# A change to a kernel

A Trainium2 kernel in Tile. Each change is traced through the code before it is run; then its result is given, and at the end why.

## The inputs

The reference program's inputs, by name, type and shape:

~~~text
x: float32 [4, 256, 56, 56]
L0_conv_w1: float32 [32, 256]
L0_conv_b1: float32 [32]
L0_conv_w2: float32 [32, 256]
L0_conv_b2: float32 [32]
L0_conv_w3: float32 [256, 256]
L0_conv_b3: float32 [256]
L0_conv_wp: float32 [2, 2]
L0_conv_bp: float32 [2]
L0_conv_bn1_g: float32 [34]
L0_conv_bn1_b: float32 [34]
L0_conv_bn1_m: float32 [34]
L0_conv_bn1_v: float32 [34]
L0_conv_cw1: float32 [32, 34]
L0_conv_bn2_g: float32 [32]
L0_conv_bn2_b: float32 [32]
L0_conv_bn2_m: float32 [32]
L0_conv_bn2_v: float32 [32]
L0_conv_cw2: float32 [32, 32]
L0_conv_cb2: float32 [32]
L1_attn_qkv_w: float32 [768, 256]
L1_attn_qkv_b: float32 [768]
L1_attn_proj_w: float32 [256, 256]
L1_attn_proj_b: float32 [256]
L1_ffn_attention_mask: float32 [8, 1, 1, 4096]
L1_ffn_wr: float32 [256, 1]
L1_ffn_br: float32 [1]
L1_ffn_w1: float32 [256, 1024]
L1_ffn_b1: float32 [1024]
L1_ffn_w2: float32 [1024, 256]
L1_ffn_b2: float32 [256]
~~~

## The kernel

This version passes the check below. Parts that the changes do not touch are left out, as marked.

~~~python
from contextlib import ExitStack
import concourse.bass as bass
import concourse.tile as tile
from concourse import mybir
from concourse._compat import with_exitstack
F32 = mybir.dt.float32
BF16 = mybir.dt.bfloat16
AF = mybir.ActivationFunctionType
ALU = mybir.AluOpType
AX = mybir.AxisListType
PSUM = bass.MemoryType.PSUM
DRAM = bass.MemoryType.DRAM
P = 128
NB = 4
C = 256
H = W = 56
HW = H * W
KS = 7
PAD = 3
KK = KS * KS
WP = W + 2 * PAD
REL = 32
SH = 8
BN_EPS = GN_EPS = 1e-5
LN_EPS = 1e-5
NH = 8
DH = 32
SCALE = DH**-0.5
# ... lines 29 to 31 left out
CH = 8 * W
NCH = HW // CH
NT = (HW + P - 1) // P
# ... lines 35 to 41 left out
COL = {name: i for i, name in enumerate(COLS)}
def view(t, offset, dims):
    return bass.AP(t.tensor, t.offset + offset, [list(t.ap[0])] + [list(d) for d in dims])
# ... lines 45 to 53 left out
ROW, COLUMN = 0, 1
SLOTS = (
# ... lines 56 to 61 left out
RB = 4
# ... lines 63 to 66 left out
def conv_layer(ctx: ExitStack, tc: tile.TileContext, d, xs: bass.AP):
    nc = tc.nc
    x = d["x"]
    const = ctx.enter_context(tc.tile_pool(name="conv_const", bufs=1))
    dram = ctx.enter_context(tc.tile_pool(name="conv_dram", bufs=1, space=DRAM))
# ... lines 72 to 93 left out
    same = const.tile([P, P], F32, name="same")
    nc.scalar.dma_start(same, d["same"])
    eps = const.tile([P, 1], F32, name="eps")
    nc.vector.memset(eps, GN_EPS)
    col = lambda name: par[:, COL[name] : COL[name] + 1]
# ... lines 99 to 105 left out
    prp = ctx.enter_context(tc.tile_pool(name="pre_psum", bufs=1, space=PSUM))
    with tc.tile_pool(name="pos", bufs=1) as pp:
# ... lines 108 to 112 left out
        for i in range(0, PLANE, CH):
# ... lines 114 to 118 left out
            pt = pp.tile([2, CH], F32, tag="pt", name=f"pt{i}", bufs=3)
# ... lines 120 to 124 left out
        for j in range(2):
# ... lines 126 to 129 left out
            for t, (ki, kj, way, taps) in enumerate(SLOTS):
                src = ppd[j, ki : ki + 1, kj : kj + 1]
# ... lines 132 to 141 left out
        nc.scalar.activation(cen, cen, AF.Relu, bias=tp1, scale=sp1)
# ... lines 143 to 148 left out
    sp = ctx.enter_context(tc.tile_pool(name="pre_small", bufs=2))
    stp = ctx.enter_context(tc.tile_pool(name="stag", bufs=1))
    ap = ctx.enter_context(tc.tile_pool(name="a12", bufs=3))
    x3p = ctx.enter_context(tc.tile_pool(name="x3", bufs=2))
# ... lines 153 to 157 left out
    mm = ctx.enter_context(tc.tile_pool(name="mm", bufs=2, space=PSUM))
    accp = ctx.enter_context(tc.tile_pool(name="acc", bufs=2, space=PSUM))
    zp = ctx.enter_context(tc.tile_pool(name="z", bufs=1, space=PSUM))
    ve, te, se, sy = (
        InOrder(tc, e) for e in (nc.vector, nc.tensor, nc.scalar, nc.sync)
    )
    blocks = [(n, b) for n in range(NB) for b in range(H // RB)]
    held = {}
    def statistics(n):
        xv = x[n].rearrange("(c p) f -> p c f", p=P)
        st = sp.tile([P, 2, NCH, 6], F32, tag="st", name=f"st{n}")
# ... lines 169 to 188 left out
        rs = sp.tile([P, 2], F32, tag="rs", name=f"rs{n}")
# ... lines 190 to 194 left out
    def planes(n, q):
        gm, rs = held["norm", n]
        f = slice(q * CH, (q + 1) * CH)
        at = f"{n}_{q}"
# ... lines 199 to 206 left out
        pt = prp.tile([P, 512], F32, tag="pre", name=f"p12_{at}")
# ... lines 208 to 219 left out
        for g in range(2):
            pt = prp.tile([P, 512], F32, tag="pre", name=f"p3_{at}_{g}")
# ... lines 222 to 232 left out
        rows = stag[:, :2].rearrange("p a h w -> p (a h) w")
# ... lines 234 to 237 left out
        for _ in range(3):
# ... lines 239 to 247 left out
        for of, to in places:
# ... lines 249 to 255 left out
    def shifted(n, b, c, w, which):
        for way, t, rows in ((COLUMN, c, RB + 2 * PAD), (ROW, w, RB)):
            for g in range(4):
                off = b * RB * WP + (g * WP if way == ROW else g)
# ... lines 260 to 269 left out
    def load_values(k):
        n, b = blocks[k]
        xc = x3p.tile([P, SH, RB + 2 * PAD, WP], F32, tag="xc", name=f"xc_{k}")
# ... lines 273 to 281 left out
    def load_relation(k):
# ... lines 283 to 287 left out
        src = a1d[n, :, b * FB4 : (b + 1) * FB4]
# ... lines 289 to 293 left out
    def relation(k):
# ... lines 295 to 298 left out
        for i, (a, z) in enumerate(GROUPS):
            m = z - a
            ki, kj, way, taps = SLOTS[a]
            pn = taps * REL
            pos = yp.tile([8, 4, FB4], F32, tag="pos", name=f"pos_{k}_{i}")
            sy.dma_start(pos[:, :m], posd[:, a:z, b * FB4 : (b + 1) * FB4])
            first = patch(ac, aw, a, 0)
# ... lines 306 to 318 left out
            p1 = mm.tile([P, 4, 256], F32, tag="mm", name=f"p1_{k}_{i}")
# ... lines 320 to 328 left out
            p2 = mm.tile([P, 4, 256], F32, tag="mm", name=f"p2_{k}_{i}")
# ... lines 330 to 334 left out
    def softmax(k):
# ... lines 336 to 351 left out
        for a, e in ((0, 7), (7, 10), (10, 13)):
            pn = SLOTS[a][3] * REL
# ... lines 354 to 360 left out
        for t in range(NS):
            pn = SLOTS[t][3] * REL
            te.matmul(
                z[:, 0, :FB4], same[:pn], lg[:pn, t], start=t == 0, stop=t == NS - 1,
                skip_group_check=True,
# ... lines 366 to 372 left out
    def values(k):
        xc, xw, xr = held["x", k]
        lg = held.pop(("lg", k))
        acc = accp.tile([P, 512], F32, tag="acc", name=f"acc_{k}")
        held["acc", k] = acc
        def add(t, pn, pr):
            for j in range(4):
                te.matmul(
                    acc[j * REL : (j + 1) * REL, : 2 * FB4], same[:pn, :REL],
                    pr[:pn, 2 * j : 2 * j + 2], start=t == 0, stop=t == NS - 1,
                    skip_group_check=True,
                )
        last = None
        for t in range(NS):
            pn = SLOTS[t][3] * REL
# ... lines 388 to 395 left out
            if last:
                add(*last)
            last = t, pn, pr
            yield
        add(*last)
    def finish(k):
        n, b = blocks[k]
        f = slice(b * FB4, (b + 1) * FB4)
        _, _, xr = held.pop(("x", k))
        acc, rz = held.pop(("acc", k)), held.pop(("rz", k))
        yield
        o = smp.tile([P, 2, FB4], F32, tag="o", name=f"o_{k}")
        ve.tensor_tensor(
            o, acc[:, : 2 * FB4].rearrange("p (s f) -> p s f", s=2),
            rz.unsqueeze(1).to_broadcast([P, 2, FB4]), ALU.mult,
        )
        nc.gpsimd.tensor_tensor(xr, xr, o, ALU.add)
        for _ in range(3):
            yield
        for j in range(4):
            sy.dma_start(quarters(xs, n, j)[:, :, f], xr[j * REL : (j + 1) * REL])
    def whole(steps):
        for _ in steps:
            pass
    whole(statistics(0))
    for q in range(NCH):
        whole(planes(0, q))
    nk = len(blocks)
    for k in range(-2, nk + 1):
# ... lines 425 to 430 left out
        steps = []
        for at, make in ((k, values), (k + 1, softmax), (k + 2, relation), (k - 1, finish)):
            if 0 <= at < nk:
                steps.append(make(at))
        n, b = divmod(k, H // RB)
        if 0 <= k < nk and n + 1 < NB:
            if b == 0:
                steps.append(statistics(n + 1))
            elif b <= NCH:
                steps.append(planes(n + 1, b - 1))
        while steps:
            steps = [s for s in steps if next(s, held) is not held]
class InOrder:
    def __init__(self, tc, engine):
        self.tc, self.engine = tc, engine
    def __getattr__(self, name):
        of = getattr(self.engine, name)
        return lambda *a, **k: self.tc.keep_in_program_order(of(*a, **k))
def layer_norm(nc, ps, pool, mean_w, eps, src, dst, n, width, at):
    p = ps.tile([P, 2, 512], F32, tag="mm", name=f"ln_p_{at}")
    for c in range(2):
        nc.tensor.matmul(p[:, 0, :n], mean_w, src[:, c], start=c == 0, stop=c == 1)
    xc = pool.tile([P, 2, width], F32, tag="ln_xc", name=f"ln_xc_{at}")
    nc.vector.tensor_tensor(
        xc[:, :, :n], src, p[:, 0:1, :n].to_broadcast([P, 2, n]), ALU.subtract
    )
    nc.scalar.activation(dst, xc[:, :, :n], AF.Square)
    for c in range(2):
        nc.tensor.matmul(p[:, 1, :n], mean_w, dst[:, c], start=c == 0, stop=c == 1)
    rs = pool.tile([P, 1, width], F32, tag="ln_rs", name=f"ln_rs_{at}")
    nc.scalar.activation(rs[:, 0, :n], p[:, 1, :n], AF.Sqrt, bias=eps)
    nc.vector.reciprocal(rs[:, 0, :n], rs[:, 0, :n])
    nc.vector.tensor_tensor(
        dst, xc[:, :, :n], rs[:, :, :n].to_broadcast([P, 2, n]), ALU.mult
    )
NP = DH * (DH - 1) // 2
NF = 512
FB = NF // P
LS = 2 * DH + 1
@with_exitstack
# ... lines 471 to 476 stand in the diff
    kp = ctx.enter_context(tc.tile_pool(name="k", bufs=2))
# ... lines 478 to 492 stand in the diff
    ident = const.tile([P, P], F32, name="aident")
    nc.sync.dma_start(ident, d["ident"])
    pairs = const.tile([P, NF], F32, name="pairs")
    nc.sync.dma_start(pairs, d["pairs"])
    pair_to = const.tile([P, FB + 1, P], F32, name="pair_to")
# ... lines 498 to 504 stand in the diff
    mean_w = const.tile([P, P], F32, name="amean")
    nc.vector.memset(mean_w, 1.0 / C)
    eps = const.tile([P, 1], F32, name="aeps")
    nc.vector.memset(eps, LN_EPS)
    NKV = 4
    vts, lss = [], []
    for i in range(NKV):
        v = const.tile([P, 2, 3, DH], F32, name=f"v{i}")
        nc.gpsimd.memset(v[:, :, 1], 1.0)
        ls = const.tile([P, 4, LS], F32, name=f"ls{i}")
        nc.gpsimd.memset(ls[:, :, 2 * DH :], 1.0)
# ... lines 516 to 733 stand in the diff
    const = ctx.enter_context(tc.tile_pool(name="ffn_const", bufs=1))
    tp = ctx.enter_context(tc.tile_pool(name="ft", bufs=2))
    up = ctx.enter_context(tc.tile_pool(name="u", bufs=2))
    rp = ctx.enter_context(tc.tile_pool(name="rank", bufs=2))
    lnp = ctx.enter_context(tc.tile_pool(name="ffn_ln", bufs=2))
    hp = ctx.enter_context(tc.tile_pool(name="h", bufs=2))
    cp = ctx.enter_context(tc.tile_pool(name="cmp", bufs=4))
    mm = ctx.enter_context(tc.tile_pool(name="ffn_mm", bufs=2, space=PSUM))
    ps1 = ctx.enter_context(tc.tile_pool(name="ffn_ps1", bufs=2, space=PSUM))
    ps2 = ctx.enter_context(tc.tile_pool(name="ffn_ps2", bufs=1, space=PSUM))
    par = const.tile([P, len(COLS)], F32, name="fpar")
    nc.sync.dma_start(par, d["par"])
    col = lambda name: par[:, COL[name] : COL[name] + 1]
    w1 = const.tile([P, 2, FF], F32, name="fw1")
    nc.sync.dma_start(w1, d["ffn_w1"].rearrange("(c p) o -> p c o", p=P))
    w2 = const.tile([P, FF // P, C], F32, name="fw2")
    nc.sync.dma_start(w2, d["ffn_w2"].rearrange("(c p) o -> p c o", p=P))
    ident = const.tile([P, P], F32, name="fident")
    nc.sync.dma_start(ident, d["ident"])
    later = const.tile([P, P], F32, name="later")
    nc.sync.dma_start(later, d["later"])
    mean_w = const.tile([P, P], F32, name="fmean")
    nc.vector.memset(mean_w, 1.0 / C)
    eps = const.tile([P, 1], F32, name="feps")
    nc.vector.memset(eps, LN_EPS)
    ones = const.tile([P, P], BF16, name="ones")
    nc.vector.memset(ones, 1.0)
    wr = const.tile([P, 2, P], F32, name="wr")
    for c in range(2):
        nc.vector.tensor_copy(wr[:, c], col(f"wr_{c}").to_broadcast([P, P]))
    full = HW // P
    for b in range(NB):
        t = tp.tile([P, 2, HW], F32, tag="t", name=f"ft{b}")
        u = up.tile([P, 2, HW], F32, tag="u", name=f"u{b}")
        wrow = rp.tile([P, HW], F32, tag="wrow", name=f"wrow{b}")
        for q in range(NCH):
            f = slice(q * CH, (q + 1) * CH)
            nc.sync.dma_start(t[:, :, f], ts[b, :, f].rearrange("(c p) f -> p c f", p=P))
        for q in range(NCH):
            f = slice(q * CH, (q + 1) * CH)
            at = f"f{b}_{q}"
            layer_norm(nc, mm, lnp, mean_w, eps, t[:, :, f], u[:, :, f], CH, CH, at)
# ... lines 776 to 778 left out
            nc.scalar.activation(wrow[:, f], p[:, :CH], AF.Identity, bias=col("br"))
            nc.gpsimd.tensor_tensor(t[:, :, f], t[:, :, f], u[:, :, f], ALU.add)
        wcol = rp.tile([P, NT], F32, tag="wcol", name=f"wcol{b}")
        for m in range(0, full, 8):
            e = min(full, m + 8)
            diag = rp.tile([P, 8, P], F32, tag="diag", name=f"diag{b}_{m}", bufs=1)
            nc.vector.tensor_tensor(
                diag[:, : e - m], wrow[:, m * P : e * P].rearrange("p (t f) -> p t f", f=P),
                ident.unsqueeze(1).to_broadcast([P, e - m, P]), ALU.mult,
            )
            nc.vector.tensor_reduce(wcol[:, m:e], diag[:, : e - m], AX.X, ALU.add)
        if full < NT:
            n = HW - full * P
            last = rp.tile([P, 8, P], F32, tag="diag", name=f"last{b}", bufs=1)
            nc.vector.tensor_tensor(
                last[:n, 0, :n], wrow[:n, full * P :], ident[:n, :n], ALU.mult
            )
            nc.vector.tensor_reduce(wcol[:n, full:], last[:n, 0, :n], AX.X, ALU.add)
        for q in range(NCH):
            f0, f1 = q * CH, (q + 1) * CH
            at = f"{b}_{q}"
            pr = ps1.tile([P, 512], F32, tag="ps1", name=f"pr_{at}")
            for m in range(NT):
                m0 = m * P
                mn = min(P, HW - m0)
                before = cp.tile([P, CH], BF16, tag="cmp", name=f"cmp_{at}_{m}")
                wj = wcol[:mn, m : m + 1]
                a, z = min(max(m0, f0), f1), min(max(m0 + mn, f0), f1)
                if f0 < a:
                    nc.vector.tensor_scalar(
                        before[:mn, : a - f0], wrow[:mn, f0:a], wj, None, ALU.is_lt
                    )
                if z < f1:
                    nc.vector.tensor_scalar(
                        before[:mn, z - f0 :], wrow[:mn, z:f1], wj, None, ALU.is_le
                    )
                if a < z:
                    eq = cp.tile([P, P], BF16, tag="eq", name=f"eq_{at}_{m}")
                    nc.vector.scalar_tensor_tensor(
                        eq[:mn, : z - a], wrow[:mn, a:z], wj, later[:mn, a - m0 : z - m0],
                        ALU.is_le, ALU.mult,
                    )
                    nc.vector.scalar_tensor_tensor(
                        before[:mn, a - f0 : z - f0], wrow[:mn, a:z], wj, eq[:mn, : z - a],
                        ALU.is_lt, ALU.max,
                    )
                nc.tensor.matmul(
                    pr[:, :CH], ones[:mn], before[:mn], start=m == 0, stop=m == NT - 1
                )
            mw = cp.tile([P, CH], F32, tag="mw", name=f"mw_{at}", bufs=2)
            nc.vector.scalar_tensor_tensor(
                mw, pr[:, :CH], float(TOPK), wrow[:, f0:f1], ALU.is_lt, ALU.mult
            )
            h = hp.tile([P, FF // P, CH], F32, tag="h", name=f"h_{at}")
            for k in range(0, FF // P, 2):
                p = mm.tile([P, 2, 512], F32, tag="mm", name=f"ph_{at}_{k}")
                for i in range(2):
# ... lines 836 to 840 left out
                    nc.scalar.activation(
                        h[:, k + i], p[:, i, :CH], AF.Gelu_apprx_tanh, bias=col(f"fb1_{k + i}")
# ... lines 843 to 845 left out
            for c in range(2):
# ... lines 847 to 849 left out
                        start=k == 0, stop=k == FF // P - 1,
                    )
                nc.vector.scalar_tensor_tensor(
                    y[:, c], p[:, c, :CH], col(f"fb2_{c}"), mw, ALU.add, ALU.mult
                )
            nc.vector.tensor_tensor(y, y, t[:, :, f0:f1], ALU.add)
            nc.sync.dma_start(out[b, :, f0:f1].rearrange("(c p) f -> p c f", p=P), y)
def tile_hybrid(tc: tile.TileContext, d, out: bass.AP):
    with tc.tile_pool(name="scratch", bufs=1, space=DRAM) as dram:
        xs = dram.tile([NB, C, HW], F32, name="xs")
        ts = dram.tile([NB, C, HW], F32, name="ts")
        conv_layer(tc, d, xs)
        attn_layer(tc, d, xs, ts)
        ffn_layer(tc, d, ts, out)
def pair_constants():
    import numpy as np
    i, j = np.triu_indices(DH, 1)
    n = np.arange(NP)
    eye = np.eye(DH, dtype=np.float32)
    pairs = np.zeros((DH, NF), np.float32)
    pairs[i, n] = pairs[j, n] = 1
    to_sq = np.zeros((NF, DH), np.float32)
    to_sq[n, i] = to_sq[n, j] = -0.5
    pair_to = np.zeros((FB + 1, P, P), np.float32)
    pair_to[:FB] = np.tile(to_sq.reshape(FB, P, DH), (1, 1, 4))
    pair_to[FB] = 0.5 * np.eye(P, dtype=np.float32)
    rest_to = np.zeros((LS, NF + 2 * P), np.float32)
    rest_to[:DH, :NF] = -0.5 * pairs
    rest_to[2 * DH, NP] = CSHIFT * CSHIFT
    rest_to[:DH, NF : NF + P] = np.tile(0.5 + DH / 2 * eye, (1, 4))
# ... lines 880 to 886 stand in the diff
        "pair_to": pair_to.transpose(1, 0, 2),
        "rest_to": rest_to,
        "unit": unit,
        "own": own,
    }
def layouts(inputs):
    import numpy as np
    f = lambda k: np.asarray(inputs[k])
    c = lambda k: f(f"L0_conv_{k}")
    rep = lambda a: np.tile(a, NB)
    cols = {}
    for k in "gbmv":
        cols[f"bn1_{k}"] = rep(c(f"bn1_{k}")[:REL])
        cols[f"bn2_{k}"] = rep(c(f"bn2_{k}"))
    cols["b1"], cols["b2"], cols["cb2"] = rep(c("b1")), rep(c("b2")), rep(c("cb2"))
    def halves(name, a, n=2):
        for i in range(n):
            cols[f"{name}_{i}"] = a[i * P : (i + 1) * P]
    halves("b3", c("b3").reshape(REL, SH).T.reshape(-1))
    halves("q", f("L1_attn_qkv_b")[:C])
    halves("k", f("L1_attn_qkv_b")[C : 2 * C])
    halves("pb", f("L1_attn_proj_b"))
    halves("fb1", f("L1_ffn_b1"), 8)
    halves("fb2", f("L1_ffn_b2"))
    cols["br"] = np.tile(f("L1_ffn_br"), P)
    halves("wr", f("L1_ffn_wr")[:, 0])
    def diag(w):
        out = np.zeros((P, P), np.float32)
        for n in range(NB):
            out[n * REL : (n + 1) * REL, n * REL : (n + 1) * REL] = w.T
        return out
    def reflected(n):
        lin = np.linspace(-1.0, 1.0, n, dtype=np.float32)
        return np.pad(lin, PAD, mode="reflect")
    g = np.arange(P) // (C // 32)
    cw1 = c("cw1")
    return {
        "x": f("x").reshape(NB, C, HW),
        "par": np.stack([cols[k] for k in COLS], axis=1),
        "par_pos": np.repeat(
            np.stack([c(f"bn1_{k}")[REL:] for k in "gbmv"], axis=1), 4 * NS, axis=0
        ),
        "ident": np.eye(P, dtype=np.float32),
        "turn": np.stack([np.roll(np.eye(P, dtype=np.float32), r, axis=0) for r in (64, 32)], 1),
        "same": np.tile(np.eye(REL, dtype=np.float32), (4, 4)),
        "gavg": (g[:, None] == g[None, :]).astype(np.float32) / np.float32(C // 32),
        "later": (np.arange(P)[None, :] > np.arange(P)[:, None]).astype(np.float32),
        "loc": np.stack(
            [
                np.broadcast_to(reflected(W)[None, :], (WP, WP)),
                np.broadcast_to(reflected(H)[:, None], (WP, WP)),
            ]
        ).reshape(2, WP * WP),
        "wpT": c("wp").T,
        "bp": c("bp")[:, None],
        "w12T": np.concatenate([c("w1"), c("w2")]).T,
        "w3T": c("w3").reshape(REL, SH, C).transpose(1, 0, 2).reshape(C, C).T,
        "cw1_diag": diag(cw1[:, :REL]),
        "cw1_pos": np.einsum("gh,oj->gjho", np.eye(4), cw1[:, REL:]).reshape(8, P)
        .astype(np.float32),
        "cw2_diag": diag(c("cw2")),
# ... lines 948 to 954 stand in the diff
def kernel(**inputs):
    import numpy as np
    import concourse.bacc as bacc
    from concourse.bass_utils import run_bass_kernel_spmd
    nc = bacc.Bacc("TRN2", target_bir_lowering=False, num_devices=1)
    arrays, d = {}, {}
    for name, a in layouts(inputs).items():
        a = np.ascontiguousarray(a)
        arrays[f"in_{name}"] = a
        d[name] = nc.dram_tensor(
            f"in_{name}", a.shape, mybir.dt.from_np(a.dtype), kind="ExternalInput"
        ).ap()
    out = nc.dram_tensor("out", (NB, C, HW), F32, kind="ExternalOutput").ap()
    with tile.TileContext(nc) as tc:
        tile_hybrid(tc, d, out)
    r = run_bass_kernel_spmd(nc, [arrays], core_ids=[0])
    return r.results[0]["out"].reshape(NB, C, H, W)
~~~

## The check

Each version is built for the chip and then run in the instruction-level simulator with its race detector on. The run must end, and the outputs must be finite and agree with the reference within bounds. A version can fail by a data race, a semaphore race, a deadlock, NaN or inf, wrong values, a read of memory that it has not written, or a refusal by the build. The simulator fills memory that was never written with NaN and refuses most reads of bytes that still belong to an earlier tile. Tile gives a tile its slot at its first write; tiles of one tag take their slots in the order in which the code first writes them, while other ready work may be reordered; a deadlock over slots is found when the kernel is built. The race detector takes semaphore waits and drains, with what follows from them, as order. Queue order serves between TensorE's matmuls and transposes, except in the row-tile case below; on another engine it does not order a compute instruction's write after an earlier compute instruction's read, whatever the distance. It also counts as data races, when nothing orders them, two engines on one PSUM bank and 32-partition quadrant, reads included; two matmuls from different row tiles of one tiling mode into one bank and quadrant; and two Pool instructions in which different Q7 cores both read or both write the same 16 partitions, the cores being counted from each operand's start partition. A wait on an engine's compute instruction covers its earlier compute instructions. Most reads of SBUF or PSUM bytes last written under another tensor's name are refused, padding included.

## Change 1, to the kernel above

~~~diff
--- before.py
+++ after.py
@@ -471,6 +471,7 @@
 def attn_layer(ctx: ExitStack, tc: tile.TileContext, d, xs: bass.AP, ts: bass.AP):
     nc = tc.nc
     const = ctx.enter_context(tc.tile_pool(name="attn_const", bufs=1))
+    dram = ctx.enter_context(tc.tile_pool(name="attn_dram", bufs=3, space=DRAM))
     tp = ctx.enter_context(tc.tile_pool(name="t", bufs=3))
     xnp = ctx.enter_context(tc.tile_pool(name="xn", bufs=2))
     lnp = ctx.enter_context(tc.tile_pool(name="attn_ln", bufs=2))
@@ -478,15 +479,20 @@
     php = ctx.enter_context(tc.tile_pool(name="phi", bufs=4))
     cp = ctx.enter_context(tc.tile_pool(name="coef", bufs=2))
     stp = ctx.enter_context(tc.tile_pool(name="sums", bufs=1))
+    qp = ctx.enter_context(tc.tile_pool(name="q", bufs=2))
     outp = ctx.enter_context(tc.tile_pool(name="attn_out", bufs=2))
     mm = ctx.enter_context(tc.tile_pool(name="attn_mm", bufs=2, space=PSUM))
-    accp = ctx.enter_context(tc.tile_pool(name="attn_acc", bufs=2, space=PSUM))
+    accp = ctx.enter_context(tc.tile_pool(name="attn_acc", bufs=1, space=PSUM))
+    sm = ctx.enter_context(tc.tile_pool(name="attn_sm", bufs=1, space=PSUM))
+    ve, te, se, sy = (
+        InOrder(tc, e) for e in (nc.vector, nc.tensor, nc.scalar, nc.sync)
+    )
     par = const.tile([P, len(COLS)], F32, name="apar")
     nc.sync.dma_start(par, d["par"])
     col = lambda name: par[:, COL[name] : COL[name] + 1]
     wqkv = const.tile([P, 2, 3 * C], F32, name="wqkv")
     nc.sync.dma_start(wqkv, d["qkv_wT"].rearrange("(c p) o -> p c o", p=P))
-    wo = const.tile([P, 2, C], F32, name="wo")
+    wo = const.tile([P, 4, C], F32, name="wo")
     nc.sync.dma_start(wo, d["proj_wT"].rearrange("(c p) o -> p c o", p=P))
     kvb = const.tile([P, 2, C], F32, name="kvb")
     nc.sync.dma_start(kvb, d["kv_b"].unsqueeze(0).to_broadcast([P, 2, C]))
@@ -498,7 +504,7 @@
     nc.sync.dma_start(pair_to, d["pair_to"])
     rest_to = const.tile([LS, NF + 2 * P], F32, name="rest_to")
     nc.sync.dma_start(rest_to, d["rest_to"])
-    own = const.tile([P, 4, DH], F32, name="own")
+    own = const.tile([P, 4, 2, DH], F32, name="own")
     nc.sync.dma_start(own, d["own"])
     unit = const.tile([P, 2], F32, name="unit")
     nc.sync.dma_start(unit, d["unit"])
@@ -516,218 +522,329 @@
         vts.append(v)
         lss.append(ls)
     QB = 512
-    nkv = 0
-    for b in range(NB):
-        xn = xnp.tile([P, 2, HW], F32, tag="xn", name=f"xn_{b}")
-        for q in range(0, HW, QB):
+    TILES = [(k, i) for k in range(FB) for i in range(2)]
+    xns, held = {}, {}
+    def load(b, q, tag):
+        t = tp.tile([P, 2, CH], F32, tag=tag, name=f"{tag}{b}_{q}")
+        sy.dma_start(
+            t, xs[b, :, q * CH : (q + 1) * CH].rearrange("(c p) f -> p c f", p=P)
+        )
+        return t
+    def inverse(tile_, rows, n, at, root=False):
+        m = len(rows) * n
+        pn = P if m % P == 0 else 112
+        w = m // pn
+        r = lnp.tile([P, w], F32, tag=f"inv{w}", name=f"inv_{at}")
+        for i, row in enumerate(rows):
+            part = pn // len(rows)
+            sy.dma_start(r[i * part : (i + 1) * part], view(row, 0, [[w, part], [1, w]]))
+        for _ in range(4):
+            yield
+        if root:
+            se.activation(r[:pn], r[:pn], AF.Sqrt, bias=eps[:pn])
+            yield
+        ve.reciprocal(r[:pn], r[:pn])
+        flat = dram.tile([len(rows), n], F32, tag=f"flat{w}", name=f"flat_{at}")
+        sy.dma_start(flat.rearrange("r (a w) -> (r a) w", w=w), r[:pn])
+        for i in range(len(rows)):
+            part = P // len(rows)
+            sy.dma_start(
+                tile_[i * part : (i + 1) * part], flat[i : i + 1].to_broadcast([part, n])
+            )
+        for _ in range(5):
+            yield
+    def normalise(b, q):
+        t = load(b, q, "t")
+        for _ in range(3):
+            yield
+        p = sm.tile([P, 512], F32, tag="sm", name=f"mean_{b}_{q}")
+        for c in range(2):
+            te.matmul(p[:, :CH], mean_w, t[:, c], start=c == 0, stop=c == 1)
+        xc = lnp.tile([P, 2, CH], F32, tag="xc", name=f"xc_{b}_{q}")
+        ve.tensor_tensor(xc, t, p[:, :CH].unsqueeze(1).to_broadcast([P, 2, CH]), ALU.subtract)
+        sq = lnp.tile([P, 2, CH], F32, tag="sq", name=f"sq_{b}_{q}", bufs=1)
+        se.activation(sq, xc, AF.Square)
+        yield
+        yield
+        p = sm.tile([P, 512], F32, tag="sm", name=f"var_{b}_{q}")
+        for c in range(2):
+            te.matmul(p[:DH, :CH], mean_w[:, :DH], sq[:, c], start=c == 0, stop=c == 1)
+        var = lnp.tile([1, CH], F32, tag="var", name=f"var_{b}_{q}")
+        ve.tensor_copy(var, p[:1, :CH])
+        yield
+        rs = lnp.tile([P, CH], F32, tag="rs", name=f"rs_{b}_{q}")
+        yield from inverse(rs, [var], CH, f"ln{b}_{q}", root=True)
+        ve.tensor_tensor(
+            xns[b][:, :, q * CH : (q + 1) * CH], xc,
+            rs.unsqueeze(1).to_broadcast([P, 2, CH]), ALU.mult,
+        )
+    def keys(b, g):
+        xn = xns[b]
+        accs = accp.tile([P, 2, 512], F32, tag="acc", name=f"accs_{b}_{g}")
+        accq = accp.tile([P, 2, 256], F32, tag="accq", name=f"accq_{b}_{g}")
+        held["sums", b, g] = accs, accq
+        kts = {}
+        def channels(q):
             n = min(QB, HW - q)
-            t = tp.tile([P, 2, QB], F32, tag="t", name=f"t{b}_{q}")
-            nc.sync.dma_start(
-                t[:, :, :n], xs[b, :, q : q + n].rearrange("(c p) f -> p c f", p=P)
-            )
-            layer_norm(
-                nc, mm, lnp, mean_w, eps, t[:, :, :n], xn[:, :, q : q + n], n, QB, f"{b}_{q}"
-            )
-        coef, coefd = [], []
+            p = sm.tile([P, 512], F32, tag="sm", name=f"pk_{b}_{g}_{q}")
+            for c in range(2):
+                te.matmul(
+                    p[:, :n], wqkv[:, c, C + g * P : C + (g + 1) * P], xn[:, c, q : q + n],
+                    start=c == 0, stop=c == 1,
+                )
+            kts[q] = kp.tile([P, QB], F32, tag="kT", name=f"kT_{b}_{g}_{q}")
+            ve.tensor_scalar(kts[q][:, :n], p[:, :n], col(f"k_{g}"), None, ALU.add)
+        def tokens(m):
+            m0 = m * P
+            mn = min(P, HW - m0)
+            v, ls = vts[m % NKV], lss[m % NKV]
+            p = sm.tile([P, 512], F32, tag="sm", name=f"pv_{b}_{g}_{m}")
+            for c in range(2):
+                te.matmul(
+                    p[:mn, : 2 * P], xn[:, c, m0 : m0 + mn],
+                    wqkv[:, c, C:].rearrange("p (i o) -> p i o", i=2)[:, :, g * P : (g + 1) * P],
+                    start=c == 0, stop=c == 1,
+                )
+            ve.tensor_tensor(
+                ls[:mn, :, DH : 2 * DH],
+                p[:mn, :P].rearrange("p (h e) -> p h e", e=DH),
+                kvb[:mn, 0, g * P : (g + 1) * P].rearrange("p (h e) -> p h e", e=DH),
+                ALU.add,
+            )
+            ve.tensor_tensor(
+                v[:mn, :, 0::2],
+                p[:mn, P : 2 * P].rearrange("p (h i e) -> p h i e", i=2, e=DH),
+                kvb[:mn, 1, g * P : (g + 1) * P].rearrange("p (h i e) -> p h i e", i=2, e=DH),
+                ALU.add,
+            )
+            nc.gpsimd.tensor_tensor(
+                ls[:mn, :, :DH], ls[:mn, :, DH : 2 * DH], ls[:mn, :, DH : 2 * DH], ALU.mult
+            )
+        def features(m, i):
+            m0 = m * P
+            mn = min(P, HW - m0)
+            q = m0 // QB * QB
+            p = mm.tile([P, 2, 512], F32, tag="mm", name=f"pf{i}_{b}_{g}_{m}")
+            for j in range(2):
+                r = slice((2 * i + j) * DH, (2 * i + j + 1) * DH)
+                te.matmul(
+                    p[:mn, j, :NP], kts[q][r, m0 - q : m0 - q + mn], pairs[r, :NP],
+                    start=True, stop=True,
+                )
+            phi = php.tile([P, 2, 512], F32, tag="phi", name=f"phi{i}_{b}_{g}_{m}")
+            se.activation(phi[:mn, :, :NP], p[:mn, :, :NP], AF.Square)
+            return phi
+        def add(m, i, phi):
+            mn = min(P, HW - m * P)
+            v, ls = vts[m % NKV], lss[m % NKV]
+            first, last = m == 0, m == NT - 1
+            vj = [v[:mn, i, j : j + 2].rearrange("p i e -> p (i e)") for j in range(2)]
+            half = [slice(j * 2 * DH, (j + 1) * 2 * DH) for j in range(2)]
+            for j in range(2):
+                te.matmul(accs[half[j], i, :NP], vj[j], phi[:mn, j, :NP], start=first, stop=last)
+            for j in range(2):
+                te.matmul(
+                    accq[half[j], i, :LS], vj[j], ls[:mn, 2 * i + j],
+                    start=first and i == 0, stop=last, skip_group_check=True,
+                )
+        channels(0)
+        tokens(0)
+        yield
+        tokens(1)
+        waiting = []
+        for m in range(NT):
+            for i in range(2):
+                waiting.append((m, i, features(m, i)))
+                if i == 0 and m + 2 < NT:
+                    tokens(m + 2)
+                if i == 1 and m % 4 == 2 and (m + 2) * P < HW:
+                    channels((m + 2) * P)
+                if len(waiting) > 2:
+                    add(*waiting.pop(0))
+                yield
+        for w in waiting:
+            add(*w)
+    def coefficients(b, g):
+        at = f"{b}_{g}"
+        accs, accq = held.pop(("sums", b, g))
+        st = stp.tile([P, 2, NF + P], F32, tag="st", name=f"st_{at}")
+        for i in range(2):
+            ve.tensor_copy(st[:, i, :NP], accs[:, i, :NP])
+        ve.tensor_copy(st[:, :, NF : NF + LS], accq[:, :, :LS])
+        yield
+        yield
+        sums = stp.tile([P, FB + 1, 4, 2, DH], F32, tag="sums", name=f"sums_{at}")
+        def spread(k0, k1, kn, p):
+            for k in range(k0, k1):
+                for i in range(2):
+                    te.transpose(
+                        p[:kn, (k - k0) * 256 + i * P : (k - k0) * 256 + (i + 1) * P],
+                        st[:, i, k * P : k * P + kn], ident,
+                    )
+            for j in range(2):
+                for w in range(2):
+                    s = view(p, j * 64 + (w ^ j) * DH, [[256, k1 - k0], [P, 2], [1, DH]])
+                    ve.tensor_copy(sums[:kn, k0:k1, j::2, w], s[:kn])
+        for k0, k1, kn in ((0, 2, P), (2, 3, P), (3, 4, NP - 3 * P), (4, 5, LS)):
+            spread(k0, k1, kn, sm.tile([P, 512], F32, tag="sm", name=f"pt{k0}_{at}"))
+            yield
+        sf = sums.rearrange("p k h w e -> p k (h w e)")
+        cf = cp.tile([P, FB, 4, 2, DH], F32, tag="cf", name=f"cf_{at}")
+        cff = cf.rearrange("p k h w e -> p k (h w e)")
+        kns = (P, P, P, NP - 3 * P)
+        for k in range(0, FB, 2):
+            p = sm.tile([P, 2, 256], F32, tag="sm", name=f"pc{k}_{at}")
+            for i in range(2):
+                kn = kns[k + i]
+                te.matmul(p[:, i], pair_to[:kn, FB], sf[:kn, k + i], start=True, stop=False)
+                te.matmul(
+                    p[:, i], rest_to[:, (k + i) * P : (k + i + 1) * P], sf[:LS, FB],
+                    start=False, stop=True,
+                )
+            ve.tensor_copy(cff[:, k : k + 2], p)
+            yield
+        p = sm.tile([P, 2, 256], F32, tag="sm", name=f"pd_{at}")
+        for k in range(FB):
+            te.matmul(p[:, 0], pair_to[: kns[k], k], sf[: kns[k], k], start=k == 0, stop=False)
+        te.matmul(p[:, 0], rest_to[:, NF : NF + P], sf[:LS, FB], start=False, stop=True)
+        te.matmul(p[:, 1], rest_to[:, NF + P :], sf[:LS, FB], start=True, stop=True)
+        cd = cp.tile([P, 2, 4, 2, DH], F32, tag="cd", name=f"cd_{at}")
+        ve.tensor_tensor(
+            cd.rearrange("p i h w e -> p i (h w e)"), p,
+            own.rearrange("p h w e -> p (h w e)").unsqueeze(1).to_broadcast([P, 2, 256]),
+            ALU.mult,
+        )
+        held["coef", b, g] = cf, cd
+        yield
+    def project(b, q):
+        f = slice(q * CH, (q + 1) * CH)
+        qT = qp.tile([P, 2, CH], F32, tag="qT", name=f"qT_{b}_{q}")
+        q2 = qp.tile([P, 2, CH], F32, tag="q2", name=f"q2_{b}_{q}")
+        held["q", b, q] = qT, q2
         for g in range(2):
-            accs = accp.tile([P, 2, 512], F32, tag="acc", name=f"accs_{b}_{g}")
-            accq = accp.tile([P, 2, 512], F32, tag="acc", name=f"accq_{b}_{g}")
-            for q in range(0, HW, QB):
-                n = min(QB, HW - q)
-                at = f"{b}_{g}_{q}"
-                p = mm.tile([P, 2, 512], F32, tag="mm", name=f"pk_{at}")
-                for c in range(2):
-                    nc.tensor.matmul(
-                        p[:, 0, :n], wqkv[:, c, C + g * P : C + (g + 1) * P], xn[:, c, q : q + n],
-                        start=c == 0, stop=c == 1,
+            p = sm.tile([P, 512], F32, tag="sm", name=f"pq{g}_{b}_{q}")
+            for c in range(2):
+                te.matmul(
+                    p[:, :CH], wqkv[:, c, g * P : (g + 1) * P], xns[b][:, c, f],
+                    start=c == 0, stop=c == 1,
+                )
+            ve.tensor_scalar(qT[:, g], p[:, :CH], col(f"q_{g}"), SCALE, ALU.add, ALU.mult)
+            nc.gpsimd.tensor_tensor(q2[:, g], qT[:, g], qT[:, g], ALU.mult)
+            yield
+    def queries(b):
+        waiting = []
+        def add(b, q, g, k, i, phi):
+            cf, cd = held["coef", b, g]
+            if (k, i) == TILES[0]:
+                held["acc"] = accp.tile([P, 2, 512], F32, tag="acc", name=f"acc_{b}_{q}_{g}")
+            acc = held["acc"]
+            for j in range(2):
+                te.matmul(
+                    acc[j * 2 * DH : (j + 1) * 2 * DH, i, :CH],
+                    cf[:, k, 2 * i + j].rearrange("p w e -> p (w e)"), phi[:, j, :CH],
+                    start=k == 0, stop=False, skip_group_check=True,
+                )
+            if k < FB - 1:
+                return
+            r = slice(2 * i * DH, 2 * (i + 1) * DH)
+            for s, src in enumerate(held["q", b, q][::-1]):
+                te.matmul(
+                    acc[:, i, :CH],
+                    cd[r, s, 2 * i : 2 * i + 2].rearrange("p h w e -> p (h w e)"), src[r, g],
+                    start=False, stop=s == 1, skip_group_check=True,
+                )
+            if i == 0:
+                held["av", b, q, g] = outp.tile(
+                    [P, 2, CH], F32, tag="av", name=f"av_{b}_{q}_{g}", bufs=3
+                )
+            av = held["av", b, q, g]
+            ve.tensor_copy(av[:, i], acc[:, i, :CH])
+            if i == 1:
+                later.append(divide(b, q, g))
+        for q in range(NCH):
+            for g in range(2):
+                for k, i in TILES:
+                    p = mm.tile([P, 2, 512], F32, tag="mm", name=f"pg{k}{i}_{b}_{q}_{g}")
+                    qT = held["q", b, q][0]
+                    for j in range(2):
+                        r = slice((2 * i + j) * DH, (2 * i + j + 1) * DH)
+                        te.matmul(
+                            p[:, j, :CH], pairs[r, k * P : (k + 1) * P], qT[r, g],
+                            start=True, stop=True,
+                        )
+                    phi = php.tile([P, 2, 512], F32, tag="phi", name=f"ph{k}{i}_{b}_{q}_{g}")
+                    se.activation(
+                        phi[:, :, :CH], p[:, :, :CH], AF.Square,
+                        bias=unit[:, int(k == FB - 1) : int(k == FB - 1) + 1],
                     )
-                kT = kp.tile([P, QB], F32, tag="kT", name=f"kT_{at}")
-                nc.vector.tensor_scalar(kT[:, :n], p[:, 0, :n], col(f"k_{g}"), None, ALU.add)
-                for m0 in range(q, q + n, P):
-                    mn = min(P, HW - m0)
-                    at = f"{b}_{g}_{m0}"
-                    first, last = m0 == 0, m0 + P >= HW
-                    v, ls = vts[nkv % NKV], lss[nkv % NKV]
-                    nkv += 1
-                    p = mm.tile([P, 2, 512], F32, tag="mm", name=f"pv_{at}")
-                    for c in range(2):
-                        nc.tensor.matmul(
-                            p[:mn, 0, : 2 * P], xn[:, c, m0 : m0 + mn],
-                            wqkv[:, c, C:].rearrange("p (i o) -> p i o", i=2)[
-                                :, :, g * P : (g + 1) * P
-                            ],
-                            start=c == 0, stop=c == 1,
-                        )
-                    nc.vector.tensor_tensor(
-                        ls[:mn, :, DH : 2 * DH],
-                        p[:mn, 0, :P].rearrange("p (h e) -> p h e", e=DH),
-                        kvb[:mn, 0, g * P : (g + 1) * P].rearrange("p (h e) -> p h e", e=DH),
-                        ALU.add,
+                    waiting.append((b, q, g, k, i, phi))
+                    if len(waiting) > 2:
+                        add(*waiting.pop(0))
+                    yield
+                    if g == 0 and (k, i) == (0, 0) and q + 1 < NCH:
+                        later.append(project(b, q + 1))
+                    if g == 0 and (k, i) == (1, 1) and b + 1 < NB:
+                        later.append(normalise(b + 1, q))
+        for w in waiting:
+            add(*w)
+    def divide(b, q, g):
+        av = held.pop(("av", b, q, g))
+        rec = outp.tile([P, 2, CH], F32, tag="rec", name=f"rec_{b}_{q}_{g}")
+        yield from inverse(
+            rec.rearrange("p i f -> p (i f)"),
+            [av[(2 * j + 1) * DH : (2 * j + 1) * DH + 1].rearrange("p i f -> p (i f)")
+             for j in range(2)],
+            2 * CH, f"{b}_{q}_{g}",
+        )
+        ve.tensor_tensor(av, av, rec, ALU.mult)
+        if g == 0:
+            held["o", b, q] = av
+            return
+        yield
+        both = held.pop(("o", b, q)), av
+        t = load(b, q, "tr")
+        y = outp.tile([P, 2, CH], F32, tag="y", name=f"y_{b}_{q}")
+        for c in range(2):
+            p = sm.tile([P, 512], F32, tag="sm", name=f"po{c}_{b}_{q}")
+            for g in range(2):
+                for i in range(2):
+                    te.matmul(
+                        p[:, :CH], wo[:, 2 * g + i, c * P : (c + 1) * P], both[g][:, i],
+                        start=g + i == 0, stop=g + i == 2,
                     )
-                    nc.vector.tensor_tensor(
-                        v[:mn, :, 0::2],
-                        p[:mn, 0, P : 2 * P].rearrange("p (h i e) -> p h i e", i=2, e=DH),
-                        kvb[:mn, 1, g * P : (g + 1) * P].rearrange(
-                            "p (h i e) -> p h i e", i=2, e=DH
-                        ),
-                        ALU.add,
-                    )
-                    nc.gpsimd.tensor_tensor(
-                        ls[:mn, :, :DH], ls[:mn, :, DH : 2 * DH], ls[:mn, :, DH : 2 * DH],
-                        ALU.mult,
-                    )
-                    for i in range(2):
-                        p = mm.tile([P, 2, 512], F32, tag="mm", name=f"pf{i}_{at}")
-                        for j in range(2):
-                            r = slice((2 * i + j) * DH, (2 * i + j + 1) * DH)
-                            nc.tensor.matmul(
-                                p[:mn, j, :NP], kT[r, m0 - q : m0 - q + mn], pairs[r, :NP],
-                                start=True, stop=True,
-                            )
-                        phi = php.tile([P, 2, 512], F32, tag="phi", name=f"phi{i}_{at}")
-                        nc.scalar.activation(phi[:mn, :, :NP], p[:mn, :, :NP], AF.Square)
-                        for j in range(2):
-                            o = slice(j * 2 * DH, (j + 1) * 2 * DH)
-                            vj = v[:mn, i, j : j + 2].rearrange("p i e -> p (i e)")
-                            nc.tensor.matmul(
-                                accs[o, i, :NP], vj, phi[:mn, j, :NP], start=first, stop=last
-                            )
-                            nc.tensor.matmul(
-                                accq[o, i, :LS], vj, ls[:mn, 2 * i + j], start=first, stop=last
-                            )
-            at = f"{b}_{g}"
-            st = stp.tile([P, 2, NF + P], F32, tag="st", name=f"st_{at}")
-            nc.vector.tensor_copy(st[:, :, :NP], accs[:, :, :NP])
-            nc.vector.tensor_copy(st[:, :, NF : NF + LS], accq[:, :, :LS])
-            sums = stp.tile([P, FB + 1, 2, 4, DH], F32, tag="sums", name=f"sums_{at}")
-            p0 = mm.tile([P, 2, 512], F32, tag="mm", name=f"pt0_{at}")
-            p1 = mm.tile([P, 2, 512], F32, tag="mm", name=f"pt1_{at}")
-            tr = [p0[:, k // 2, (k % 2) * 256 : (k % 2 + 1) * 256] for k in range(FB)]
-            tr.append(p1[:, 0, :256])
-            for k in range(FB + 1):
-                kn = (P, P, P, NP - 3 * P, LS)[k]
-                for i in range(2):
-                    nc.tensor.transpose(
-                        tr[k][:kn, i * P : (i + 1) * P], st[:, i, k * P : k * P + kn], ident
-                    )
-            for k0, k1, kn, src in ((0, 3, P, p0), (3, 4, NP - 3 * P, p0), (4, 5, LS, p1)):
-                off = 0 if src is p1 else k0 * 256
-                for j in range(2):
-                    for w in range(2):
-                        s = view(
-                            src, off + j * 64 + (w ^ j) * DH, [[256, k1 - k0], [P, 2], [1, DH]]
-                        )[:kn]
-                        nc.vector.tensor_copy(sums[:kn, k0:k1, w, j::2], s)
-            sf = sums.rearrange("p k w h e -> p k (w h e)")
-            pc = mm.tile([P, 2, 512], F32, tag="mm", name=f"pc_{at}")
-            pd = mm.tile([P, 2, 512], F32, tag="mm", name=f"pd_{at}")
-            for k in range(FB):
-                kn = (P, P, P, NP - 3 * P)[k]
-                o = pc[:, k // 2, (k % 2) * 256 : (k % 2 + 1) * 256]
-                nc.tensor.matmul(o, pair_to[:kn, FB], sf[:kn, k], start=True, stop=False)
-                nc.tensor.matmul(
-                    o, rest_to[:, k * P : (k + 1) * P], sf[:LS, FB], start=False, stop=True
-                )
-            for k in range(FB):
-                kn = (P, P, P, NP - 3 * P)[k]
-                nc.tensor.matmul(
-                    pd[:, 0, :256], pair_to[:kn, k], sf[:kn, k], start=k == 0, stop=False
-                )
-            nc.tensor.matmul(
-                pd[:, 0, :256], rest_to[:, NF : NF + P], sf[:LS, FB], start=False, stop=True
-            )
-            nc.tensor.matmul(
-                pd[:, 1, :256], rest_to[:, NF + P :], sf[:LS, FB], start=True, stop=True
-            )
-            cf = cp.tile([P, FB, 2, 4, DH], F32, tag="cf", name=f"cf_{at}")
-            nc.vector.tensor_copy(
-                cf.rearrange("p (i k) w h e -> p i (k w h e)", i=2), pc
-            )
-            cd = cp.tile([P, 2, 2, 4, DH], F32, tag="cd", name=f"cd_{at}")
-            for i in range(2):
-                nc.vector.tensor_tensor(
-                    cd[:, i].rearrange("p w h e -> p w (h e)"),
-                    pd[:, i, :256].rearrange("p (w o) -> p w o", w=2),
-                    own.rearrange("p h e -> p (h e)").unsqueeze(1).to_broadcast([P, 2, P]),
-                    ALU.mult,
-                )
-            coef.append(cf)
-            coefd.append(cd)
-        for q in range(NCH):
-            f = slice(q * CH, (q + 1) * CH)
-            oT = outp.tile([P, 2, CH], F32, tag="oT", name=f"oT_{b}_{q}")
-            t = tp.tile([P, 2, QB], F32, tag="t", name=f"tr{b}_{q}")
-            nc.sync.dma_start(t[:, :, :CH], xs[b, :, f].rearrange("(c p) f -> p c f", p=P))
-            qT = outp.tile([P, 2, CH], F32, tag="qT", name=f"qT_{b}_{q}")
-            q2 = outp.tile([P, 2, CH], F32, tag="q2", name=f"q2_{b}_{q}")
-            p = mm.tile([P, 2, 512], F32, tag="mm", name=f"pq_{b}_{q}")
-            for g in range(2):
-                for c in range(2):
-                    nc.tensor.matmul(
-                        p[:, g, :CH], wqkv[:, c, g * P : (g + 1) * P], xn[:, c, f],
-                        start=c == 0, stop=c == 1,
-                    )
-            for g in range(2):
-                nc.vector.tensor_scalar(
-                    qT[:, g], p[:, g, :CH], col(f"q_{g}"), SCALE, ALU.add, ALU.mult
-                )
-            nc.gpsimd.tensor_tensor(q2, qT, qT, ALU.mult)
-            for g in range(2):
-                at = f"{b}_{q}_{g}"
-                cf, cd = coef[g], coefd[g]
-                acc = accp.tile([P, 2, 512], F32, tag="acc", name=f"acc_{at}")
-                num, den = acc[:, 0, :CH], acc[:, 1, :CH]
-                for i, src in enumerate((q2, qT)):
-                    nc.tensor.matmul(
-                        num, cd[:, i, 0].rearrange("p h e -> p (h e)"), src[:, g],
-                        start=i == 0, stop=False, skip_group_check=True,
-                    )
-                    for h in range(2):
-                        nc.tensor.matmul(
-                            den[(1 - h) * 64 : (2 - h) * 64],
-                            cd[:, i, 1, 2 * h : 2 * h + 2].rearrange("p h e -> p (h e)"),
-                            src[:, g], start=i == 0, stop=False, skip_group_check=True,
-                        )
-                for k in range(FB):
-                    for i in range(2):
-                        p = mm.tile([P, 2, 512], F32, tag="mm", name=f"pg{k}{i}_{at}")
-                        for j in range(2):
-                            r = slice((2 * i + j) * DH, (2 * i + j + 1) * DH)
-                            nc.tensor.matmul(
-                                p[:, j, :CH], pairs[r, k * P : (k + 1) * P], qT[r, g],
-                                start=True, stop=True,
-                            )
-                        phi = php.tile([P, 2, 512], F32, tag="phi", name=f"ph{k}{i}_{at}")
-                        nc.scalar.activation(
-                            phi[:, :, :CH], p[:, :, :CH], AF.Square,
-                            bias=unit[:, int(k == FB - 1) : int(k == FB - 1) + 1],
-                        )
-                        for w in range(2):
-                            for j in range(2):
-                                h = 2 * i + j
-                                o = (h + 2 * w) % 4 * DH
-                                nc.tensor.matmul(
-                                    acc[o : o + DH, w, :CH], cf[:, k, w, h], phi[:, j, :CH],
-                                    start=False, stop=k == FB - 1, skip_group_check=True,
-                                )
-                rec = outp.tile([P, CH], F32, tag="rec", name=f"rec_{at}")
-                nc.vector.reciprocal(rec, den)
-                for i in range(2):
-                    o, r = slice(64 * i, 64 * i + 64), slice(64 - 64 * i, 128 - 64 * i)
-                    nc.vector.tensor_tensor(oT[o, g], num[o], rec[r], ALU.mult)
-            p = mm.tile([P, 2, 512], F32, tag="mm", name=f"po_{b}_{q}")
-            for c in range(2):
-                for g in range(2):
-                    nc.tensor.matmul(
-                        p[:, c, :CH], wo[:, g, c * P : (c + 1) * P], oT[:, g],
-                        start=g == 0, stop=g == 1,
-                    )
-            y = outp.tile([P, 2, CH], F32, tag="y", name=f"y_{b}_{q}")
-            for c in range(2):
-                nc.vector.scalar_tensor_tensor(
-                    y[:, c], p[:, c, :CH], col(f"pb_{c}"), t[:, c, :CH], ALU.add, ALU.add
-                )
-            nc.sync.dma_start(ts[b, :, f].rearrange("(c p) f -> p c f", p=P), y)
+            ve.scalar_tensor_tensor(
+                y[:, c], p[:, :CH], col(f"pb_{c}"), t[:, c], ALU.add, ALU.add
+            )
+            yield
+        sy.dma_start(ts[b, :, q * CH : (q + 1) * CH].rearrange("(c p) f -> p c f", p=P), y)
+    later = []
+    def aside():
+        later[:] = [s for s in later if next(s, held) is not held]
+    def run(steps):
+        for _ in steps:
+            aside()
+    for b in range(NB + 1):
+        if b < NB:
+            xns[b] = xnp.tile([P, 2, HW], F32, tag="xn", name=f"xn_{b}")
+        if b == 0:
+            for q in range(NCH):
+                later.append(normalise(0, q))
+                for _ in range(9):
+                    aside()
+            while later:
+                aside()
+            continue
+        run(keys(b - 1, 0))
+        later.append(coefficients(b - 1, 0))
+        aside()
+        run(keys(b - 1, 1))
+        later.append(coefficients(b - 1, 1))
+        later.append(project(b - 1, 0))
+        for _ in range(2):
+            aside()
+        run(queries(b - 1))
+    while later:
+        aside()
 @with_exitstack
 def ffn_layer(ctx: ExitStack, tc: tile.TileContext, d, ts: bass.AP, out: bass.AP):
     nc = tc.nc
@@ -880,7 +997,7 @@
     rest_to[DH : 2 * DH, NF + P :] = np.tile(2 * CSHIFT * eye, (1, 4))
     unit = np.zeros((P, 2), np.float32)
     unit[NP % P, 1] = 1
-    own = np.zeros((P, 4, DH), np.float32)
+    own = np.zeros((P, 4, 2, DH), np.float32)
     own[np.arange(P), np.arange(P) // DH] = 1
     return {
         "pairs": np.tile(pairs, (4, 1)),
@@ -948,7 +1065,9 @@
         "qkv_wT": f("L1_attn_qkv_w").T,
         "kv_b": f("L1_attn_qkv_b")[C:].reshape(2, C),
         **pair_constants(),
-        "proj_wT": f("L1_attn_proj_w").T,
+        "proj_wT": np.pad(
+            f("L1_attn_proj_w").T.reshape(NH, DH, C), ((0, 0), (0, DH), (0, 0))
+        ).reshape(2 * C, C),
         "ffn_w1": f("L1_ffn_w1"),
         "ffn_w2": f("L1_ffn_w2"),
     }
~~~

### Trace

1. Hunks in order.
   - Pools: DRAM pool `attn_dram` (3 bufs), `qp` (2), `attn_acc` cut to 1 buf, `attn_sm` added, and `ve/te/se/sy` wrappers.
   - Constants: `wo` becomes [P,4,C]; `own` becomes [P,4,2,DH].
   - Body: generators `inverse`, `normalise`, `keys`, `coefficients`, `project`, `queries`, `divide`, driven by `run` and `aside`. Head data is laid out (h, w, e).
   - Host: `own` reshaped, and `proj_wT` padded to 512 rows.

2. PSUM space. `mm` is [P,2,512] × 2 = 4 banks, `acc` is 2, `accq` [P,2,256] is 1, and `sm` is 1. That is exactly 8.

3. SBUF space per partition. Constants come to about 29.5 KB and `xn` to 50176 bytes. `t` and `tr` take 21504, `lnp` about 18.3 KB, `kT` 4096 and `phi` 16384. `cf`/`cd` take 12288, `st`/`sums` 10240, `qT`/`q2` 14336 and `av`/`rec`/`y` 25088. The total is about 202 KB against about 212,800 bytes, so roughly 11 KB is spare.

4. Does sharing one bank in `accq` lose a sum? The flag is `start=first and i == 0`. At m=0, i=0 the j=0 matmul clears quadrants 0–1 and j=1 clears quadrants 2–3. For i=1 columns 256.. have clear bits, so the first write overwrites and later ones add. The order is (0,0) then (0,1) through `waiting.pop(0)`. `accs` has one bank per i, and its j halves are in different quadrants. Sums survive.

5. Are `v`/`ls` overwritten too early? At (m,0) `tokens(m + 2)` writes slot (m-2)%4. Iteration t=2m-1 popped (m-2,1), so both adds of m-2 were issued. A new `keys` call writes slots 0 and 1 after the final flush. `kT` has 2 bufs: `channels(1024)` comes at m=6, after features 0..3. The last call, at m=22, is `channels(3072)` with n=64, which m=24 uses.

6. `acc`/`accq` have one buffer. After `run(keys(b - 1, 0))`, one `aside()` runs the first step of `coefficients`, which copies both tiles before `keys(…,1)` writes them. Two asides follow `keys(…,1)`, so the copies precede `queries`. Within `queries`, a new `acc` is first written at TILES[0], after both `ve.tensor_copy(av[:, i], …)`.

7. Is `held["coef", b, 1]` present when read? `coefficients` sets it on its 9th call. The first g=1 add is at iteration 10, after 2+10 asides. It is present. g=0 finished during `keys(…,1)`.

8. `qT` with 2 bufs is tight. `project(b, q+1)` is appended after the yield of iteration 0. Iteration 1 then issues `add` for (q-1,1,3,1), the last reader of the old slot. Only its aside calls `project`. The old reader precedes the new write.

9. `av` with 3 bufs: could ordered queues form a slot cycle? Number iterations from a batch's start. `av_n` is first written at 8n+8, and call c of its `divide` falls at 8n+8+c. The g=0 tile is last read by the g=1 `divide` at call 12, thus at 16+12=28 for n=0. `av_3` is written at 32, so the reader comes first in program order. `rec` is written at call 5 and read at 10; two later tiles come 16 iterations on. `inv14` lives from call 1 to 5. In the opening phase `xc` lives from call 4 to 17 with starts 9 apart: xc0 is last read at aside 17 and xc2 is written at 22. `sm` tiles are written and evacuated inside one step everywhere.

10. `xn`: `normalise(1,6)` gets 12 asides inside `queries(0)` and needs 17. `keys` reads columns from 2688 upward only around m=18, some 36 asides later. The write is therefore emitted before the read. `xn_{b+1}` reuses the slot of `xn_{b-1}`, whose readers are all issued.

11. `inverse` shapes. Layer norm: 448 % 128 is 64, so pn=112, w=4, part=112; view [[4,112],[1,4]] covers 448. Division: 2·896=1792, pn=128, w=14, part=64; two rows fill 128 partitions. `flat` views as (r a) × w, 112×4 or 128×14. Broadcasts fill all 128 partitions. The source pattern is [1,112,4] against a destination [112,4]. Counts agree and the source steps stay within one partition, which is legal for SBUF. Whether the builder accepts the extra unit dimension is not settled by the printed lines, and the Trainium skill does not say. Tile's dependencies make the broadcast wait for the DRAM write.

12. Head layout. `v` is (v, 1, v): half 0 gives (num, den), half 1 (den, num). `view(p, j*64 + (w ^ j)*DH, …)` picks num for w=0 in both, and writes h=j, j+2. `cf[:, k, 2i+j]` then gives num rows then den rows in half j. The den rows are 32 and 96, which match `(2*j+1)*DH`. The `cd` stationary (h w e) has the same 128-column order, and `own` masks by head. Its rows r match those of `src[r, g]`.

13. `wo` slice 2g+i holds heads 4g+2i and +1, each 32 weights then 32 zeros. The den rows of `av` become about 1 times zero, which is finite. Flags `g + i == 0` and `== 2` hit the first and last of four matmuls.

14. Row tiles. Feature matmuls use tiles (2i+j)·32 with j in separate banks. The K=64 `cd` matmuls put i=0 and i=1 in different banks. K=128 matmuls into the same bank are another tiling mode. `av` copies of bank 0 run beside writes of bank 1 only, since one PE or DVE access per bank is ordered by the tile's dependency.

15. Unwritten bytes. `sums` is read at `[:kns[k], k]` and `[:LS, FB]`, exactly the rows copied. `st` is transposed only over columns 0..495 and 512..576. `cf` is written on all 128 rows. The `var` matmul writes p[:32] and the copy reads row 0. All Pool operands in the changed code start at partition 0. No VectorE instruction has two PSUM inputs.

16. Weighing. No fault follows from the printed lines. The riskiest new accesses are the slot reuses under ordered queues. For `qT` the iteration-1 `add` precedes the aside. For `av` the last reader at 28 precedes the write at 32, which closes it. The remaining doubt is the DMA shape in step 11. A pass is forecast.

Verdict before the run: it passes the check (chance of passing: 77 in 100).

### Result

The version passed the check. It also gave the right result on a Trainium2 chip.

## Why change 1 passed

A near version deadlocked:

~~~text
DeadlockException: Deadlock detected!
Tile pv_1_0_7_16527 (needed by I-16528, InstMatmult from kernel.py::448) is waiting for a slot of tag 'sm' of pool 'attn_sm' (bufs=1); all of that tag's slots are held by po0_0_6_16517.
If the tiles on a line above must be live at the same time, raise bufs= for their tag or give some of them another tag.
  line 1086, in kernel: with tile.TileContext(nc) as tc:
~~~

From that version to this one:

~~~diff
--- before.py
+++ after.py
@@ -531,5 +531,5 @@
         )
         return t
-    def inverse(tile_, rows, n, at):
+    def inverse(tile_, rows, n, at, root=False):
         m = len(rows) * n
         pn = P if m % P == 0 else 112
@@ -541,4 +541,7 @@
         for _ in range(4):
             yield
+        if root:
+            se.activation(r[:pn], r[:pn], AF.Sqrt, bias=eps[:pn])
+            yield
         ve.reciprocal(r[:pn], r[:pn])
         flat = dram.tile([len(rows), n], F32, tag=f"flat{w}", name=f"flat_{at}")
@@ -558,5 +561,4 @@
         for c in range(2):
             te.matmul(p[:, :CH], mean_w, t[:, c], start=c == 0, stop=c == 1)
-        yield
         xc = lnp.tile([P, 2, CH], F32, tag="xc", name=f"xc_{b}_{q}")
         ve.tensor_tensor(xc, t, p[:, :CH].unsqueeze(1).to_broadcast([P, 2, CH]), ALU.subtract)
@@ -568,10 +570,9 @@
         for c in range(2):
             te.matmul(p[:DH, :CH], mean_w[:, :DH], sq[:, c], start=c == 0, stop=c == 1)
-        yield
-        dev = lnp.tile([1, CH], F32, tag="dev", name=f"dev_{b}_{q}")
-        se.activation(dev, p[:1, :CH], AF.Sqrt, bias=eps[:1])
+        var = lnp.tile([1, CH], F32, tag="var", name=f"var_{b}_{q}")
+        ve.tensor_copy(var, p[:1, :CH])
         yield
         rs = lnp.tile([P, CH], F32, tag="rs", name=f"rs_{b}_{q}")
-        yield from inverse(rs, [dev], CH, f"ln{b}_{q}")
+        yield from inverse(rs, [var], CH, f"ln{b}_{q}", root=True)
         ve.tensor_tensor(
             xns[b][:, :, q * CH : (q + 1) * CH], xc,
@@ -644,5 +645,6 @@
             for j in range(2):
                 te.matmul(
-                    accq[half[j], i, :LS], vj[j], ls[:mn, 2 * i + j], start=first, stop=last
+                    accq[half[j], i, :LS], vj[j], ls[:mn, 2 * i + j],
+                    start=first and i == 0, stop=last, skip_group_check=True,
                 )
         channels(0)
@@ -811,9 +813,8 @@
                         start=g + i == 0, stop=g + i == 2,
                     )
-            yield
             ve.scalar_tensor_tensor(
                 y[:, c], p[:, :CH], col(f"pb_{c}"), t[:, c], ALU.add, ALU.add
             )
-        yield
+            yield
         sy.dma_start(ts[b, :, q * CH : (q + 1) * CH].rearrange("(c p) f -> p c f", p=P), y)
     later = []
~~~

The easiest place to break is tag `sm`: one buffer, shared by `normalise`, `keys`, `coefficients`, `project` and `divide`, whose steps interleave while `InOrder` fixes program order on TensorE and VectorE. Here every `sm` tile is written and read out before the next `yield`; in `divide`, `ve.scalar_tensor_tensor(` directly follows the four `po` matmuls.

The near version had a `yield` between them. `divide(0, 6, 1)` is appended when `queries(0)` ends. Its 11th call issues `po0_0_6`, after the 11th yield of `keys(1, 0)`, the one that ends m=4, i=1. The next trip is m=5, i=0, which calls `tokens(7)`, whose matmul needs the slot for `pv_1_0_7`. In that order the only reader that frees `po0_0_6` stands behind pv's own VectorE readers, and those need the blocked matmul. The message names exactly this pair. That the wrappers' order closes the cycle is read from the code.

`normalise` was changed in the same way: the `yield` after the mean matmul is gone, and the variance is copied out by `ve.tensor_copy(var, p[:1, :CH])` in its own step, with the root moved into `inverse`. Whether those two places alone would deadlock was not run.

The trace in hindsight. The forecast was right. Step 9 decided it: "tiles are written and evacuated inside one step everywhere". That clause holds for every `sm` tile, though it was not unfolded, and the last step named `qT` and `av` as riskiest instead. The recounts agree: `normalise` takes 17 calls, coefficients are set on call 9, `av_0` is last read at 28 and `av_3` written at 32. Step 11 left open whether the builder takes the reshaping DMA into `r`, whose source has an extra unit dimension; the build and the correct chip result settle that. Step 3 rests in part on the unprinted length of `COLS`, which the build settles too.

To carry over. When generators interleave under fixed engine order and share a one-buffer PSUM tag, check that no `yield` after which another tile of that tag can be written first stands between a tile's first write and its last read.
